# A change to a kernel

A Trainium2 kernel in raw Bass. Each change is traced through the code before it is run; then its result is given, and at the end why.

## The inputs

From the reference program:

~~~python
kernel_name = 'mk_cond_seq_d1_seqx_r2_5cddd0'
~~~

The reference program's inputs, by name, type and shape:

~~~text
x: float32 [64, 128, 512]
cond_1024: float32 [64, 512]
L0_cond_norm1_w: float32 [512]
L0_cond_film1_w: float32 [512, 1024]
L0_cond_film1_b: float32 [1024]
L0_cond_q_w: float32 [512, 512]
L0_cond_q_b: float32 [512]
L0_cond_k_w: float32 [512, 512]
L0_cond_k_b: float32 [512]
L0_cond_v_w: float32 [512, 512]
L0_cond_v_b: float32 [512]
L0_cond_proj_w: float32 [512, 512]
L0_cond_proj_b: float32 [512]
L0_cond_norm2_w: float32 [512]
L0_cond_film2_w: float32 [512, 1024]
L0_cond_film2_b: float32 [1024]
L0_cond_mlp_w1: float32 [512, 2048]
L0_cond_mlp_b1: float32 [2048]
L0_cond_mlp_w2: float32 [2048, 512]
L0_cond_mlp_b2: float32 [512]
~~~

## The kernel

This version passes the check below. Parts that the changes do not touch are left out, as marked.

~~~python
from contextlib import ExitStack
import concourse.bass as bass
from concourse import mybir
F32 = mybir.dt.float32
F32R = mybir.dt.float32r
ACT = mybir.ActivationFunctionType
ALU = mybir.AluOpType
AX_X = mybir.AxisListType.X
P = 128
EPS = 1e-6
GB = 4
TOK = GB * P
PAIR = 2 * TOK
KD = 4
D = KD * P
WARM_UP = 10
SBUF_BASE = 16512
RING = 8
WOUT = 8
SLOTS = 56
UP_ORDER = ("P1", "P6", "P7", "P5", "P2", "P4", "P3")
DOWN_ORDER = ("P1", "P5", "P6", "P7", "P2", "P4", "P3")
SPLIT_ORDER = ("P6", "P7", "P4", "P1", "P5", "P2", "P3")
PREP_ORDER = ("P1", "P2", "P4", "P5", "P6", "P7", "P3")
BANK = {"P1": 0, "P2": 0, "P6": 1, "P7": 2, "P4": 2, "P5": 3, "P3": 3}
FRESH = ("P1", "P6", "P7", "P5")
def column_map(KH):
    at, out = 0, {}
    for name, n in (("n1", KD), ("f1b", 2 * KD), ("bq", KD), ("bk", KD), ("bv", KD), ("bp", KD),
                    ("n2", KD), ("f2b", 2 * KD), ("b2", KD), ("b1", KH)):
        out[name] = (at, at + n)
        at += n
    return out
def split3(hi_a, lo_a, hi_b, lo_b):
    return ((hi_a, hi_b), (lo_a, hi_b), (hi_a, lo_b))
def tokens(b):
    return slice(b * P, (b + 1) * P)
def by_batch(a):
    return a.rearrange("p (b t) -> p b t", t=P)
def wait_used(engine, sem, uses):
    if uses > 0:
        engine.wait_ge(sem, uses)
def stream(p, phase, i):
    return 2 * SLOTS * p + SLOTS * phase + i
def cond_block_kernel(nc, x, xT, cols, bias_rows, condT, wqT, wkT, wq, wk, wvT, wp, wpT, f1w, f2w, w1, w2,
                      outT, x2T, wu, wd, rs, rs2):
    B, N, _ = x.shape
    H = w1.shape[1]
    KH = H // P
    HALF = KH // 2
    GROUPS = B // GB
    PAIRS = GROUPS // 2
    SCALE = float(D) ** -0.5
    ROOT_D = float(D) ** 0.5
    assert N == P and x.shape[2] == D and KH == 16 and GROUPS == 16
    LAST = GROUPS - 1
    CHUNKS = 2 * HALF // 2
# ... lines 58 to 66 left out
    with ExitStack() as ctx:
        def at(kb, name, shape, dt=F32):
            return nc.alloc_sbuf_tensor_at(name, shape, dt, offset=SBUF_BASE + int(kb * 1024))
        def sem(name):
            return ctx.enter_context(nc.semaphore(name))
        def sems(name, n):
            return [sem(f"{name}{i}") for i in range(n)]
        ring = [at(2 * r, f"ring{r}", [P, 2, 2, P], F32R) for r in range(RING)]
        x11, x12, x21, x22 = (at(16 + 16 * i, n, [P, HALF, TOK]) for i, n in enumerate(("x11", "x12", "x21", "x22")))
        stage_hi = [at(80 + 8 * r, f"stage_hi{r}", [P, 2, TOK], F32R) for r in range(2)]
        stage_lo = [at(84 + 8 * r, f"stage_lo{r}", [P, 2, TOK], F32R) for r in range(2)]
        sq_mlp = at(80, "sq_mlp", [P, KD, PAIR])
        sq_hi_mlp, sq_lo_mlp = at(84, "sq_hi_mlp", [P, PAIR], F32R), at(88, "sq_lo_mlp", [P, PAIR], F32R)
        hn = at(96, "hn", [P, KD, PAIR])
        op_at = {"P6": 112, "P4": 120, "P7": 128, "P1": 136, "P5": 144, "P2": 152, "P3": 160}
        op_hi = {q: at(kb, "op_hi_" + q, [P, 2, TOK], F32R) for q, kb in op_at.items()}
        op_lo = {q: at(kb + 4, "op_lo_" + q, [P, 2, TOK], F32R) for q, kb in op_at.items()}
        xres = at(168, "xres", [P, KD, PAIR])
        tmix_mlp = [at(168 + 4 * i, f"tmix{i}", [P, 2, TOK]) for i in range(3)]
# ... lines 86 to 90 left out
        def keep(name, shape, dt=F32):
            size = 4
            for n in shape[1:]:
                size *= n
            t = at(perm_at[0], name, shape, dt)
            perm_at[0] += -(-size // 32) * 32 / 1024
            return t
        film1, film2 = keep("film1", [P, 2 * KD, B]), keep("film2", [P, 2 * KD, B])
        vecs = keep("vecs", [P, cols.shape[1]])
        ident, ones_r = keep("ident", [P, P]), keep("ones_r", [P, P], F32R)
# ... lines 101 to 110 left out
                                      for i, n in enumerate(("qk_hi", "qk_lo", "vp_hi", "vp_lo")))
        h = [at(152, "h0", [P, KD, TOK]), at(48, "h1", [P, KD, TOK])]
        h_hi = [at(136, "h_hi0", [P, KD, TOK], F32R), at(56, "h_hi1", [P, KD, TOK], F32R)]
        h_lo = [at(144, "h_lo0", [P, KD, TOK], F32R), at(64, "h_lo1", [P, KD, TOK], F32R)]
        g, v = at(72, "g", [P, KD, TOK]), at(80, "v", [P, GB, D])
        probs, pT_sb = at(88, "probs", [P, GB, P]), at(90, "pT_sb", [P, TOK])
        key_bias, key_lo = at(92, "key_bias", [P, TOK]), at(92, "key_lo", [P, TOK], F32R)
        key_hi = at(94, "key_hi", [P, TOK], F32R)
        xT_in = [at(kb, f"xT_in{r}", [P, KD, TOK]) for r, kb in enumerate((168, 128, 176))]
        x_tok = at(160, "x_tok", [P, GB, D])
        norm1_row = [at(184 + 2 * r, f"norm1_row{r}", [P, TOK]) for r in range(2)]
        w1_src, w2_src = at(96, "w1_src", [P, KD, 2, 2 * P]), at(96, "w2_src", [P, 2, 2, D])
        w_sum = {q: at(104 + 2 * i, "w_sum" + q, [P, 2, 2, P]) for i, q in enumerate(("P5", "P6", "P7", "P3"))}
        w_out = [at(kb, f"w_out{r}", [P, 2, 2, 2, P], F32R)
                 for r, kb in enumerate((112, 116, 120, 124, 0, 4, 8, 12))]
        sq_attn = at(112, "sq_attn", [P, KD, PAIR])
        sq_hi_attn, sq_lo_attn = at(116, "sq_hi_attn", [P, PAIR], F32R), at(120, "sq_lo_attn", [P, PAIR], F32R)
        tmix_attn = [at(4 * i, f"tmix_attn{i}", [P, 2, TOK]) for i in range(3)]
        f1w_sb, f2w_sb = (at(0, n, [P, KD, 2 * D]) for n in ("f1w_sb", "f2w_sb"))
        wqT_sb, wkT_sb = at(96, "wqT_sb", [P, KD, D]), at(104, "wkT_sb", [P, KD, D])
        wq_hi, wq_lo, wk_hi, wk_lo = (at(112 + 8 * i, n, [P, KD, D], F32R)
                                      for i, n in enumerate(("wq_hi", "wq_lo", "wk_hi", "wk_lo")))
        wvT_sb, wp_sb = at(48, "wvT_sb", [P, KD, D]), at(56, "wp_sb", [P, KD, D])
# ... lines 134 to 138 left out
        psum = ctx.enter_context(nc.psum_tensor("psum", [P, 8, D], F32))
        ps = [psum[:, i, :] for i in range(8)]
        gv = [ps[2 * j] for j in range(KD)]
        score, pT, out_ps = ps[1], ps[3], (ps[5], ps[7])
# ... lines 143 to 145 left out
        def bank(q, s):
            return ps[2 * BANK[q] + s]
        def banks(q):
            return psum[:, 2 * BANK[q]:2 * BANK[q] + 2, :]
        sums_attn = (ps[3], ps[7])
        sums_mlp = (ps[1], ps[3])
        def col(name):
            return vecs[:, cmap[name][0]:cmap[name][1]]
        b11, b12 = hn[:, 0:2, 0:TOK], hn[:, 0:2, TOK:PAIR]
        b21, b22 = hn[:, 2:4, 0:TOK], hn[:, 2:4, TOK:PAIR]
        def tmix(m):
            return tmix_attn if m == 0 else tmix_mlp
        def op_source(m, q):
            t2, t3, t4 = tmix(m)
            return {"P1": b11, "P2": b21, "P3": b22, "P5": b12, "P6": t2[:], "P7": t3[:], "P4": t4[:]}[q]
        OPERANDS_AT = (0, 1, 6, 12, 13, 14, 22)
        down_source = {"P1": x11, "P5": x12, "P6": x12, "P7": x11, "P2": x21, "P4": x12, "P3": x22}
        def weight_blocks(c):
            if c < CHUNKS // 2:
                def view(k, r):
                    return w1_src[:, k:k + 2, r, :].rearrange("p t (j c) -> p j t c", c=P)
                return view(0, 0), view(2, 0), view(0, 1), view(2, 1)
            def view(r, d):
                return w2_src[:, :, r, d:d + 2 * P].rearrange("p j (t c) -> p j t c", c=P)
            return view(0, 0), view(1, 0), view(0, 2 * P), view(1, 2 * P)
        def x2_halves(n):
            return 32 * (n // 3 + 1)
# ... lines 173 to 189 left out
        x_scaled, h_done_dve, h_done_act, h_hi_done, h_lo_done, key_done = (
            sem(n) for n in ("x_scaled", "h_done_dve", "h_done_act", "h_hi_done", "h_lo_done", "key_done"))
        key_hi_done, key_lo_done, key_row_full, key_col_done, key_scaled_done, top_added = (
            sem(n) for n in ("key_hi_done", "key_lo_done", "key_row_full", "key_col_done", "key_scaled_done", "top_added"))
# ... lines 194 to 200 left out
        sq_done, sq_added, sq_hi_done, sq_lo_done, stat_full, stat_read, stat_loaded = (
            sem(n) for n in ("sq_done", "sq_added", "sq_hi_done", "sq_lo_done", "stat_full", "stat_read", "stat_loaded"))
        eps2_done, rstd2_done, rstd2_stored, row2_loaded = (
            sem(n) for n in ("eps2_done", "rstd2_done", "rstd2_stored", "row2_loaded"))
        hn_scaled, mod_dve, mod_act, mixed, op_hi_done, op_lo_done = (
            sem(n) for n in ("hn_scaled", "mod_dve", "mod_act", "mixed", "op_hi_done", "op_lo_done"))
# ... lines 207 to 216 left out
        def up_slot(p, jj, q):
            return stream(p, 0, 7 * jj + UP_ORDER.index(q)) + 1
        def down_slot(p, q):
            return stream(p, 1, HALF * DOWN_ORDER.index(q) + HALF - 1) + 1
# ... lines 221 to 223 left out
            def load_x_tok(m):
                wait_used(sp, summed, GB * m)
                sp.dma_start(x_tok[:], x_groups[m]).then_inc(x_tok_loaded, 16)
            def load_xT(m):
                sp.dma_start(xT_in[m % 3][:], xT_chunks[:, :, TOK * m:TOK * m + TOK]).then_inc(xT_loaded[m % 3], 16)
            def store_x2(m, half):
                sp.wait_ge(out_read, GB * m + 2 * half + 2)
                sp.dma_start(x2T_chunks[:, 2 * half:2 * half + 2, TOK * m:TOK * m + TOK],
                             xT_in[m % 3][:, 2 * half:2 * half + 2, :]).then_inc(x2_stored[m % 3], 16)
            def norm1_to_row(m):
                sp.wait_ge(rstd_done, m + 1)
                sp.dma_start(rs[m].rearrange("(p j) -> p j", p=P), rstd[:]).then_inc(rstd_stored, 16)
            def load_norm1_row(m):
                sp.wait_ge(rstd_stored, 16 * m + 16)
                sp.dma_start(norm1_row[m % 2][:], rs[m:m + 1, :].broadcast_to([P, TOK])).then_inc(row_loaded[m % 2], 16)
            def load_w_src(c):
                if c == 0:
                    sp.wait_ge(vp_full, KD)
                wait_used(sp, w_split, 7 * c)
                for r in range(2):
                    if c < CHUNKS // 2:
                        sp.dma_start(w1_src[:, :, r, :],
                                     w1_chunks[:, :, r, 2 * P * c:2 * P * c + 2 * P]).then_inc(w_src_loaded, 16)
                    else:
                        j = 2 * c - CHUNKS
                        sp.dma_start(w2_src[:, :, r, :], w2_chunks[:, j:j + 2, r, :]).then_inc(w_src_loaded, 16)
# ... lines 250 to 260 left out
            def load_hn_part(m, k):
                sp.dma_start(hn[:, k, :], x2T_chunks[:, k, PAIR * m:PAIR * m + PAIR]).then_inc(hn_loaded[k], 16)
            def hn_free(m, operands=7):
                if m == 0:
                    for r in range(WOUT):
                        sp.wait_ge(w_stored[r], 16 * (7 * CHUNKS // WOUT))
                else:
                    sp.wait_ge(op_lo_done, 7 * (m - 1) + operands)
                for n in (2 * m, 2 * m + 1):
                    sp.wait_ge(x2_stored[n % 3], x2_halves(n))
            def load_hn(m):
                hn_free(m)
                for k in range(KD):
                    load_hn_part(m, k)
            def spread_sums(m):
                sp.wait_ge(stat_read, 2 * m + 2)
                sp.dma_start(sumsq2[:], norm2_row[0:1, :].rearrange("o (p j) -> o p j", p=P)).then_inc(stat_loaded, 16)
            def norm2_to_row(m):
                sp.wait_ge(rstd2_done, m + 1)
                sp.dma_start(rs2[m].rearrange("(p j) -> p j", p=P), rstd2[:]).then_inc(rstd2_stored, 16)
            def load_norm2_row(m):
                sp.wait_ge(rstd2_stored, 16 * m + 16)
                sp.dma_start(norm2_row[:], rs2[m:m + 1, :].broadcast_to([P, PAIR])).then_inc(row2_loaded, 16)
            def load_slot(w):
                i = w % SLOTS
                if w == 0:
                    sp.wait_ge(op_lo_done, 3)
                if w >= RING:
                    sp.wait_ge(slot_done, w - RING + 1)
                src = wu if (w // SLOTS) % 2 == 0 else wd
                sp.dma_start(ring[w % RING][:].bitcast(F32).rearrange("p t h c -> p (t h c)"),
                             src[i]).then_inc(slot_loaded[w % RING], 16)
            def load_by_rows(w_sb, bias_sb, w, bias, loaded_sem):
                sp.dma_start(w_sb[:], w.rearrange("(k p) n -> p k n", p=P)).then_inc(loaded_sem, 16)
                sp.dma_start(bias_sb[:], bias_rows[bias:bias + 1, :].broadcast_to([P, D])).then_inc(loaded_sem, 16)
# ... lines 296 to 358 left out
            def store_out(p, rows, half, ready, count):
                sp.wait_ge(ready, count)
                t = PAIR * p + TOK * half
                sp.dma_start(outT_chunks[:, 2 * rows:2 * rows + 2, t:t + TOK],
                             xres[:, 2 * rows:2 * rows + 2, TOK * half:TOK * half + TOK]).then_inc(stored, 16)
# ... lines 364 to 415 left out
            def norm1(m):
                pool.wait_ge(summed, GB * m + GB)
                wait_used(pool, rstd_stored, 16 * m)
                nc.gpsimd.tensor_tensor(rstd[:], sumsq[:], eps_sum[:].broadcast_to([P, GB]),
                                        ALU.add).then_inc(eps_added, 1)
                pool.wait_ge(eps_added, m + 1)
                nc.gpsimd.tensor_tensor(rstd[:], rstd[:], minus_half[:].broadcast_to([P, GB]),
                                        ALU.pow).then_inc(rstd_done, 1)
            def norm2(m):
                pool.wait_ge(stat_loaded, 16 * m + 16)
                wait_used(pool, rstd2_stored, 16 * m)
                nc.gpsimd.tensor_tensor(rstd2[:], sumsq2[:], eps_sum[:].broadcast_to([P, 2 * GB]),
                                        ALU.add).then_inc(eps2_done, 1)
                pool.wait_ge(eps2_done, m + 1)
                nc.gpsimd.tensor_tensor(rstd2[:], rstd2[:], minus_half[:].broadcast_to([P, 2 * GB]),
                                        ALU.pow).then_inc(rstd2_done, 1)
            def sum_weights(c):
                a11, a12, a21, a22 = weight_blocks(c)
                s1, s2, s3, s4 = (w_sum[q][:] for q in ("P5", "P6", "P7", "P3"))
                pool.wait_ge(w_src_loaded, 32 * c + 32)
                nc.gpsimd.tensor_tensor(s1, a21, a22, ALU.add).then_inc(w_mixed, 1)
                nc.gpsimd.tensor_tensor(s3, a11, a21, ALU.subtract).then_inc(w_mixed, 1)
                pool.wait_ge(w_mixed, 4 * c + 1)
                nc.gpsimd.tensor_tensor(s2, s1, a11, ALU.subtract).then_inc(w_mixed, 1)
                pool.wait_ge(w_mixed, 4 * c + 3)
                nc.gpsimd.tensor_tensor(s4, a12, s2, ALU.subtract).then_inc(w_mixed, 1)
# ... lines 442 to 475 left out
        def _(pe):
            def product(bank_ap, steps, full):
                for t, (a, b) in enumerate(steps):
                    mm = pe.matmul(bank_ap, a, b, start=t == 0, stop=t == len(steps) - 1)
                if full is not None:
                    mm.then_inc(full, 1)
            def film_product(f, w, j):
                product(film_ps[f][:, j, :], [(w[:, k, tokens(j)], condT_sb[:, k, :]) for k in range(KD)],
                        film_full if j == 2 * KD - 1 else None)
            def weight_product(w, k, into, full, a_hi, a_lo, b_hi, b_lo):
                pe.wait_ge(weights_hi, 2 * (KD * w + k) + 2)
                pe.wait_ge(weights_lo, 2 * (KD * w + k) + 2)
                for c in range(KD):
                    for t, (a, b) in enumerate(split3(a_hi[:, k, tokens(c)], a_lo[:, k, tokens(c)],
                                                      b_hi[:, k, :], b_lo[:, k, :])):
                        mm = pe.matmul(into[c], a, b, start=k == 0 and t == 0, stop=k == KD - 1 and t == 2)
                    if k == KD - 1:
                        mm.then_inc(full, 1)
# ... lines 494 to 510 left out
            def v_product(n, b):
                p = n % 2
                pe.wait_ge(g_read, GB * n + b + 1)
                product(gv[b], [t for k in range(KD) for t in split3(
                    h_hi[p][:, k, tokens(b)], h_lo[p][:, k, tokens(b)], vp_hi[:, k, :], vp_lo[:, k, :])], v_full)
            def key_row(n):
                pe.wait_ge(key_hi_done, n + 1)
                pe.wait_ge(key_lo_done, n + 1)
                wait_used(pe, pT_read, n)
                product(pT, [(ones_r[:], key_hi[:]), (ones_r[:], key_lo[:])], key_row_full)
            def scores(n):
                pe.wait_ge(g_read, GB * n + GB)
                wait_used(pe, exp_done, GB * n)
                for b in range(GB):
                    product(score_b[:, b, :],
                            [(g[:, k, tokens(b)], h[n % 2][:, k, tokens(b)]) for k in range(KD)],
                            scored if b == GB - 1 else None)
            def transpose_probs(n):
                pe.wait_ge(probs_scaled, n + 1)
                wait_used(pe, pT_read, n)
                for b in range(GB):
                    mm = pe.transpose(pT[:, tokens(b)], probs[:, b, :], ident[:])
                mm.then_inc(pT_full, 1)
            def output(n, d):
                if d == 0:
                    pe.wait_ge(pT_read, n + 1)
                    pe.wait_ge(v_read, GB * n + GB)
                wait_used(pe, out_read, GB * n + d - 1)
                for b in range(GB):
                    mm = pe.matmul(out_ps[d % 2][:, tokens(b)], v[:, b, tokens(d)], pT_sb[:, tokens(b)],
                                   start=True, stop=True)
                mm.then_inc(out_full, 1)
            def sum_features(m, hi, lo, into):
                pe.wait_ge(sq_hi_done, m + 1)
                pe.wait_ge(sq_lo_done, m + 1)
                for f in range(2):
                    t = slice(TOK * f, TOK * f + TOK)
                    product(into[f], [(ones_r[:], hi[:, t]), (ones_r[:], lo[:, t])], stat_full if f == 1 else None)
            def up(p, jj, q):
                s, w = jj % 2, stream(p, 0, 7 * jj + UP_ORDER.index(q))
                if jj == 0:
                    pe.wait_ge(op_lo_done, 7 * p + SPLIT_ORDER.index(q) + 1)
                if q in FRESH:
                    if jj < 2 and p > 0:
                        pe.wait_ge({"P1": down_c11, "P6": down_u2, "P7": down_c21, "P5": down_c12}[q], p)
                    elif jj >= 2:
                        pe.wait_ge({"P1": gelu11, "P6": up_u2, "P7": up_c21, "P5": up_c12}[q], HALF * p + jj - 1)
                    if q == "P1" and jj == 3 and p < PAIRS - 1:
                        pe.wait_ge(stat_read, 2 * p + 4)
                else:
                    pe.wait_ge({"P2": up_p1_copied, "P4": up_v, "P3": up_c22}[q], HALF * p + jj + 1)
                pe.wait_ge(slot_loaded[w % RING], 16 * (w // RING + 1))
                a, to = ring[w % RING], bank(q, s)
                steps = [t for kt in range(2) for t in split3(a[:, kt, 0, :], a[:, kt, 1, :],
                                                              op_hi[q][:, kt, :], op_lo[q][:, kt, :])]
                for t, (wt, b) in enumerate(steps):
                    mm = pe.matmul(to, wt, b, start=q in FRESH and t == 0, stop=t == len(steps) - 1,
                                   skip_group_check=True)
                mm.then_inc(slot_done, 1)
            def down(p, q, ss):
                i = DOWN_ORDER.index(q)
                st = 28 * p + 4 * i + ss
                w = stream(p, 1, HALF * i + 2 * ss)
                r = st % 2
                if ss == 0:
                    if q in FRESH:
                        pe.wait_ge({"P1": gelu11, "P5": up_c12, "P6": up_u2, "P7": up_c21}[q], HALF * p + HALF)
                    else:
                        pe.wait_ge({"P2": down_p1_copied, "P4": down_v, "P3": down_c22}[q], p + 1)
                pe.wait_ge(hi_done, st + 1)
                for e in range(2):
                    pe.wait_ge(slot_loaded[(w + e) % RING], 16 * ((w + e) // RING + 1))
                    a = ring[(w + e) % RING]
                    for dt in range(2):
                        for part in range(2):
                            mm = pe.matmul(bank(q, dt), a[:, dt, part, :], stage_hi[r][:, e, :],
                                           start=q in FRESH and ss == 0 and e == 0 and part == 0, stop=False,
                                           skip_group_check=True)
                mm.then_inc(hi_used, 1)
                pe.wait_ge(lo_done, st + 1)
                for e in range(2):
                    a = ring[(w + e) % RING]
                    for dt in range(2):
                        mm = pe.matmul(bank(q, dt), a[:, dt, 0, :], stage_lo[r][:, e, :], start=False,
                                       stop=ss == 3 and e == 1, skip_group_check=True)
                    mm.then_inc(slot_done, 1)
# ... lines 597 to 614 left out
            for n in range(GROUPS):
# ... lines 616 to 621 left out
                v_product(n, 0)
                scores(n)
                v_product(n, 1)
                if n == 11:
                    pe.wait_ge(out_read, GB * n)
                    pe.wait_ge(bias_done, n + 1)
                    sum_features(0, sq_hi_attn, sq_lo_attn, sums_attn)
                v_product(n, 2)
                if n == 10:
                    pe.wait_ge(loaded["f2w"], 16)
                    pe.wait_ge(out_read, GB * n)
                    for j in range(2 * KD):
                        film_product(1, f2w_sb, j)
# ... lines 635 to 653 left out
            for p in range(PAIRS):
                for jj in range(HALF):
                    for q in UP_ORDER:
                        if p == 0 and jj == 0 and q in ("P1", "P6"):
                            continue
                        if p == 0 and jj == 1 and q in ("P5", "P7"):
                            pe.wait_ge(out_read, GB * GROUPS - (q == "P7"))
                        up(p, jj, q)
                        if q == "P6" and jj == 2 and p < PAIRS - 1:
                            pe.wait_ge(gelu11, HALF * p + 2)
                            pe.wait_ge(up_u2, HALF * p + 2)
                            sum_features(p + 1, sq_hi_mlp, sq_lo_mlp, sums_mlp)
                for q in DOWN_ORDER:
                    for ss in range(4):
                        down(p, q, ss)
        @block.scalar
        def _(act):
            def sum_squares(m):
                act.wait_ge(x_tok_loaded, 16 * m + 16)
                wait_used(act, rstd_done, m)
                for b in range(GB):
                    nc.scalar.activation(x_tok[:, b, :], x_tok[:, b, :], ACT.Square,
                                         accum_out=sumsq[:, b:b + 1]).then_inc(summed, 1)
            def modulate(m, k):
                act.wait_ge(x_scaled, KD * m + k + 1)
                for b in range(GB):
                    at_b = h[m % 2][:, k, tokens(b)]
                    c = GB * m + b
                    last = nc.scalar.activation(at_b, at_b, ACT.Identity, bias=film1[:, KD + k, c:c + 1],
                                                scale=film1[:, k, c:c + 1])
                last.then_inc(h_done_act, 1)
            def h_high(m, k):
                if k < 2:
                    act.wait_ge(h_done_dve, 2 * m + k + 1)
                else:
                    act.wait_ge(h_done_act, 2 * m + k - 1)
                nc.scalar.copy(h_hi[m % 2][:, k, :], h[m % 2][:, k, :]).then_inc(h_hi_done, 1)
            def key_high(n):
                act.wait_ge(key_done, KD * n + KD)
                wait_used(act, key_row_full, n)
                nc.scalar.copy(key_hi[:], key_bias[:]).then_inc(key_hi_done, 1)
            def keep_g(n, j):
                act.wait_ge(g_full, GB * n + j + 1)
                nc.scalar.activation(g[:, j, :], gv[j], ACT.Identity, bias=wk_bq[:, j:j + 1]).then_inc(g_read, 1)
            def keep_v(n, b):
                act.wait_ge(v_full, GB * n + b + 1)
                nc.scalar.copy(v[:, b, :], gv[b]).then_inc(v_read, 1)
            def qk_high(c):
                act.wait_ge(prod_full, c + 1)
                nc.scalar.copy(qk_hi[:, c, :], gv[c]).then_inc(prod_hi, 1)
            def vp_high(c):
                act.wait_ge(vp_full, c + 1)
                nc.scalar.copy(vp_hi[:, c, :], vp_ps[c]).then_inc(vp_hi_done, 1)
            def squares_of_pair(m, into, ks=range(KD)):
                for k in ks:
                    act.wait_ge(hn_loaded[k], 16 * m + 16)
                    nc.scalar.activation(into[:, k, :], hn[:, k, :], ACT.Square).then_inc(sq_done, 1)
            def sums_high(m, squares, hi):
                act.wait_ge(sq_added, 3 * m + 3)
                nc.scalar.copy(hi[:], squares[:, 0, :]).then_inc(sq_hi_done, 1)
            def keep_sums(m, source):
                act.wait_ge(stat_full, m + 1)
                wait_used(act, hn_scaled, KD * m)
                for f in range(2):
                    nc.scalar.copy(norm2_row[0:1, TOK * f:TOK * f + TOK], source[f][0:1, :]).then_inc(stat_read, 1)
            def modulate_pair(m, k):
                act.wait_ge(hn_scaled, KD * m + k + 1)
                for b in range(2 * GB):
                    at_b, c = hn[:, k, tokens(b)], 2 * GB * m + b
                    last = nc.scalar.activation(at_b, at_b, ACT.Identity, bias=film2[:, KD + k, c:c + 1],
                                                scale=film2[:, k, c:c + 1])
                last.then_inc(mod_act, 1)
            def operand_high(m, q):
                act.wait_ge(mixed, 4 * m + {"P6": 2, "P7": 3}.get(q, 4))
                nc.scalar.copy(op_hi[q][:], op_source(m, q)).then_inc(op_hi_done, 1)
            def gelu(sem_done, into, jj, source, tile):
                nc.scalar.activation(into[:, jj, :], source, ACT.Gelu,
                                     bias=col("b1")[:, tile:tile + 1]).then_inc(sem_done, 1)
            def gelu_12(p, jj):
                act.wait_ge(up_c12, HALF * p + jj + 1)
                gelu(gelu12, x12, jj, x12[:, jj, :], jj)
            def stage_high(st):
                p, i, ss = st // 28, st % 28 // 4, st % 4
                q = DOWN_ORDER[i]
                if st >= 2:
                    act.wait_ge(hi_used, st - 1)
                    act.wait_ge(lo_done, st - 1)
                ready, count = {"P1": (gelu11, 2), "P5": (x_t1, 2), "P6": (x_t2, 1), "P7": (x_t3, 1), "P2": (gelu21, 2),
                                "P4": (x_t4, 1), "P3": (gelu22, 2)}[q]
                act.wait_ge(ready, count * (4 * p + ss + 1))
                nc.scalar.copy(stage_hi[st % 2][:], down_source[q][:, 2 * ss:2 * ss + 2, :]).then_inc(hi_done, 1)
            for k in range(KD):
                if k == 2:
                    sum_squares(0)
                act.wait_ge(qk_loaded[k], 32)
                for hi, src in ((wq_hi, wqT_sb), (wk_hi, wkT_sb)):
                    nc.scalar.copy(hi[:, k, :], src[:, k, :]).then_inc(weights_hi, 1)
            for k in range(KD):
                act.wait_ge(vp_loaded[k], 32)
                for hi, src in ((wv_hi, wvT_sb), (wp_hi, wp_sb)):
                    nc.scalar.copy(hi[:, k, :], src[:, k, :]).then_inc(weights_hi, 1)
            for c in range(KD):
                qk_high(c)
# ... lines 757 to 768 left out
            for n in range(GROUPS):
# ... lines 770 to 807 left out
                act.wait_ge(pT_full, n + 1)
                nc.scalar.copy(pT_sb[:], pT).then_inc(pT_read, 1)
                if n < LAST:
                    keep_g(n + 1, 0)
                    if n == 9:
                        squares_of_pair(0, sq_attn, (0, 1))
                    keep_g(n + 1, 1)
                    key_high(n + 1)
                    if n == 9:
                        squares_of_pair(0, sq_attn, (2, 3))
                    if n == 10:
                        sums_high(0, sq_attn, sq_hi_attn)
            for p in range(PAIRS):
                more = p < PAIRS - 1
                for jj in range(HALF):
                    s, at_step = jj % 2, HALF * p + jj + 1
                    act.wait_ge(slot_done, up_slot(p, jj, "P1"))
                    if jj >= 2:
                        act.wait_ge(up_u2, at_step - 2)
                    nc.scalar.copy(p1_copy[:, s, :], bank("P1", s)).then_inc(up_p1_copied, 1)
                    if jj > 0:
                        gelu_12(p, jj - 1)
# ... lines 830 to 833 left out
                        stage_high(28 * p + 1)
                    act.wait_ge(up_c22, at_step)
                    gelu(gelu22, x22, jj, x22[:, jj, :], HALF + jj)
                    if jj == 0 and more:
                        squares_of_pair(p + 1, sq_mlp)
                    if jj == 1 and more:
                        sums_high(p + 1, sq_mlp, sq_hi_mlp)
                    if jj in (5, 6) and more:
                        modulate_pair(p + 1, 2 * (jj - 5))
                    act.wait_ge(slot_done, up_slot(p, jj, "P2"))
                    gelu(gelu11, x11, jj, bank("P2", s), jj)
                    act.wait_ge(up_c21, at_step)
                    gelu(gelu21, x21, jj, x21[:, jj, :], HALF + jj)
                gelu_12(p, HALF - 1)
                for k in range(28):
# ... lines 849 to 853 left out
                    if k == 3:
                        act.wait_ge(slot_done, down_slot(p, "P1"))
                        nc.scalar.copy(p1_copy[:], banks("P1")).then_inc(down_p1_copied, 1)
                    if 17 <= k < 21:
                        rows, half = ((1, 1), (0, 1), (1, 0), (0, 0))[k - 17]
# ... lines 859 to 864 left out
        def _(dve):
            def qk_low(c):
                dve.wait_ge(prod_hi, c + 1)
                dve.tensor_tensor(qk_lo[:, c, :], gv[c], qk_hi[:, c, :].bitcast(F32),
                                  ALU.subtract).then_inc(prod_lo, 1)
            def vp_low(c):
                dve.wait_ge(vp_hi_done, c + 1)
                dve.tensor_tensor(vp_lo[:, c, :], vp_ps[c], vp_hi[:, c, :].bitcast(F32),
                                  ALU.subtract).then_inc(vp_lo_done, 1)
            def film_coefs(f, film, bias, norm_w):
                dve.wait_ge(film_full, f + 1)
                for k in range(KD):
                    dve.tensor_scalar(film[:, k, :], film_ps[f][:, k, :], one_plus[:, f, k:k + 1],
                                      col(norm_w)[:, k:k + 1], ALU.add, ALU.mult)
                    last = dve.tensor_scalar(film[:, KD + k, :], film_ps[f][:, KD + k, :],
                                             col(bias)[:, KD + k:KD + k + 1], None, ALU.add)
                last.then_inc(film_read, 1)
            def weights_low(w, k, a_sb, a_hi, a_lo, b_sb, b_hi, b_lo):
                dve.wait_ge(weights_hi, 2 * (KD * w + k) + 2)
                for src, hi, lo in ((a_sb, a_hi, a_lo), (b_sb, b_hi, b_lo)):
                    dve.tensor_tensor(lo[:, k, :], src[:, k, :], hi[:, k, :].bitcast(F32),
                                      ALU.subtract).then_inc(weights_lo, 1)
            def scale_x(m):
                dve.wait_ge(xT_loaded[m % 3], 16 * (m // 3) + 16)
                dve.wait_ge(row_loaded[m % 2], 16 * (m // 2) + 16)
                for k in range(KD):
                    dve.scalar_tensor_tensor(by_batch(h[m % 2][:, k, :]), by_batch(xT_in[m % 3][:, k, :]), ROOT_D,
                                             by_batch(norm1_row[m % 2][:]), ALU.mult, ALU.mult).then_inc(x_scaled, 1)
            def modulate(m, k):
                dve.wait_ge(x_scaled, KD * m + k + 1)
                for b in range(GB):
                    at_b, c = h[m % 2][:, k, tokens(b)], GB * m + b
                    last = dve.tensor_scalar(at_b, at_b, film1[:, k, c:c + 1], film1[:, KD + k, c:c + 1],
                                             ALU.mult, ALU.add)
                last.then_inc(h_done_dve, 1)
            def h_low(m, k):
                dve.wait_ge(h_hi_done, KD * m + k + 1)
                dve.tensor_tensor(h_lo[m % 2][:, k, :], h[m % 2][:, k, :], h_hi[m % 2][:, k, :].bitcast(F32),
                                  ALU.subtract).then_inc(h_lo_done, 1)
            def key_terms(n):
                hn_, kb = h[n % 2], key_bias
                wait_used(dve, key_row_full, n)
                dve.wait_ge(h_done_act, 2 * n + 2)
                dve.wait_ge(h_done_dve, 2 * n + 2)
                dve.tensor_scalar(kb[:], hn_[:, 0, :], wq_bk[:, 0:1], bq_bk[:], ALU.mult, ALU.add).then_inc(key_done, 1)
                for k in range(1, KD):
                    dve.wait_ge(key_done, KD * n + k)
                    dve.scalar_tensor_tensor(kb[:], hn_[:, k, :], wq_bk[:, k:k + 1], kb[:], ALU.mult,
                                             ALU.add).then_inc(key_done, 1)
            def key_low(n):
                dve.wait_ge(key_hi_done, n + 1)
                dve.tensor_tensor(key_lo[:], key_bias[:], key_hi[:].bitcast(F32), ALU.subtract).then_inc(key_lo_done, 1)
            def key_column(n):
                dve.wait_ge(key_row_full, n + 1)
                wait_used(dve, pT_full, n)
                for b in range(GB):
                    dve.tensor_tensor_reduce(probs[:, b, :], pT[:, tokens(b)], ident[:], 1.0, 0.0, ALU.mult, ALU.add,
                                             key_col[:, b:b + 1]).then_inc(key_col_done, 1)
                dve.wait_ge(key_col_done, GB * n + GB)
                dve.tensor_scalar(key_scaled[:], key_col[:], SCALE, None, ALU.mult).then_inc(key_scaled_done, 1)
            def add_output(n, d):
                dve.wait_ge(out_full, GB * n + d + 1)
                at_d = xT_in[n % 3][:, d, :]
                dve.scalar_tensor_tensor(at_d, out_ps[d % 2], attn_col[:, d:d + 1], at_d, ALU.add,
                                         ALU.add).then_inc(out_read, 1)
            def add_squares(m, squares):
                dve.wait_ge(sq_done, KD * m + 4)
                dve.tensor_tensor(squares[:, 0, :], squares[:, 0, :], squares[:, 1, :], ALU.add).then_inc(sq_added, 1)
                dve.tensor_tensor(squares[:, 2, :], squares[:, 2, :], squares[:, 3, :], ALU.add).then_inc(sq_added, 1)
                dve.wait_ge(sq_added, 3 * m + 2)
                dve.tensor_tensor(squares[:, 0, :], squares[:, 0, :], squares[:, 2, :], ALU.add).then_inc(sq_added, 1)
            def sums_low(m, squares, hi, lo):
                dve.wait_ge(sq_hi_done, m + 1)
                dve.tensor_tensor(lo[:], squares[:, 0, :], hi[:].bitcast(F32), ALU.subtract).then_inc(sq_lo_done, 1)
            def scale_pair(m, ks):
                dve.wait_ge(row2_loaded, 16 * m + 16)
                for k in ks:
                    dve.scalar_tensor_tensor(by_batch(hn[:, k, :]), by_batch(hn[:, k, :]), ROOT_D,
                                             by_batch(norm2_row[:]), ALU.mult, ALU.mult).then_inc(hn_scaled, 1)
            def modulate_pair(m, k):
                dve.wait_ge(hn_scaled, KD * m + k + 1)
                for b in range(2 * GB):
                    at_b, c = hn[:, k, tokens(b)], 2 * GB * m + b
                    last = dve.tensor_scalar(at_b, at_b, film2[:, k, c:c + 1], film2[:, KD + k, c:c + 1],
                                             ALU.mult, ALU.add)
                last.then_inc(mod_dve, 1)
            def mix_t1(m):
                dve.wait_ge(mod_act, 2 * m + 1)
                dve.wait_ge(mod_dve, 2 * m + 1)
                dve.tensor_tensor(b12, b12, b11, ALU.subtract).then_inc(mixed, 1)
            def mix_t2(m):
                dve.wait_ge(mod_act, 2 * m + 2)
                dve.wait_ge(mod_dve, 2 * m + 2)
                dve.wait_ge(mixed, 4 * m + 1)
                if m == 1:
                    for n in (LAST - 1, LAST):
                        dve.wait_ge(x2_stored[n % 3], x2_halves(n))
                if m > 1:
                    dve.wait_ge(stored, 64 * (m - 1))
                dve.tensor_tensor(tmix(m)[0][:], b22, b12, ALU.subtract).then_inc(mixed, 1)
            def mix_t3(m):
                dve.wait_ge(mixed, 4 * m + 2)
                dve.tensor_tensor(tmix(m)[1][:], tmix(m)[0][:], b11, ALU.subtract).then_inc(mixed, 1)
            def mix_t4(m):
                dve.wait_ge(mixed, 4 * m + 2)
                dve.tensor_tensor(tmix(m)[2][:], b21, tmix(m)[0][:], ALU.subtract).then_inc(mixed, 1)
            def operand_low(m, q):
                dve.wait_ge(op_hi_done, 7 * m + SPLIT_ORDER.index(q) + 1)
                dve.tensor_tensor(op_lo[q][:], op_source(m, q), op_hi[q][:].bitcast(F32),
                                  ALU.subtract).then_inc(op_lo_done, 1)
            def bias_column(w_sb, bias_sb, into, loaded_sem, done):
                dve.wait_ge(loaded_sem, 32)
                for k in range(KD):
                    dve.tensor_tensor_reduce(w_sb[:, k, :], w_sb[:, k, :], bias_sb[:], 1.0, 0.0, ALU.mult, ALU.add,
                                             into[:, k:k + 1]).then_inc(done, 1)
            dve.wait_ge(loaded["vecs"], 16)
            dve.tensor_tensor_reduce(bq_bk_terms[:], col("bq"), col("bk"), 1.0, 0.0, ALU.mult, ALU.add,
                                     bq_bk[:]).then_inc(bq_bk_done, 1)
            for f, b in enumerate(("f1b", "f2b")):
                dve.tensor_scalar(one_plus[:, f, :], col(b)[:, 0:KD], 1.0, None, ALU.add).then_inc(one_plus_done, 1)
            for k in range(KD):
                weights_low(0, k, wqT_sb, wq_hi, wq_lo, wkT_sb, wk_hi, wk_lo)
# ... lines 987 to 1010 left out
            for n in range(GROUPS):
# ... lines 1012 to 1015 left out
                if n < LAST:
                    wait_used(dve, scored, n)
                    scale_x(n + 1)
                    modulate(n + 1, 0)
                    modulate(n + 1, 1)
                if n == 11:
                    sums_low(0, sq_attn, sq_hi_attn, sq_lo_attn)
                if n == 13:
                    scale_pair(0, (3,))
                if n == 14:
                    modulate_pair(0, 3)
                if n == LAST:
                    mix_t4(0)
# ... lines 1029 to 1033 left out
                dve.wait_ge(top_done, n + 1)
                dve.tensor_tensor(top[:], top[:], key_col[:], ALU.add).then_inc(top_added, 1)
                dve.wait_ge(top_added, n + 1)
                dve.wait_ge(key_scaled_done, n + 1)
                dve.scalar_tensor_tensor(exp_bias[:], top[:], -SCALE, key_scaled[:], ALU.mult,
                                         ALU.add).then_inc(bias_done, 1)
                if n == 0:
                    bias_column(wpT_sb, bv_row, attn_col, wpT_loaded, wp_bv_done)
                    dve.wait_ge(wp_bv_done, KD)
                    dve.tensor_tensor(attn_col[:], attn_col[:], col("bp"), ALU.add).then_inc(attn_col_done, 1)
                dve.wait_ge(exp_done, GB * n + GB)
                dve.reciprocal(rden[:], den[:]).then_inc(rden_done, 1)
# ... lines 1046 to 1070 left out
            add_output(LAST, 3)
            def join_up(sem_done, into, q, s, other):
                dve.tensor_tensor(into, bank(q, s), other[:, s, :], ALU.add).then_inc(sem_done, 1)
            def turn_12(p, jj):
                dve.wait_ge(gelu12, HALF * p + jj + 1)
                dve.wait_ge(gelu11, HALF * p + jj + 1)
                dve.tensor_tensor(x12[:, jj, :], x12[:, jj, :], x11[:, jj, :], ALU.subtract).then_inc(x_t1, 1)
            def stage_low(st):
                p, i, ss = st // 28, st % 28 // 4, st % 4
                dve.wait_ge(hi_done, st + 1)
                if st >= 2:
                    dve.wait_ge(slot_done, stream((st - 2) // 28, 1, 2 * ((st - 2) % 28) + 2))
                dve.tensor_tensor(stage_lo[st % 2][:], down_source[DOWN_ORDER[i]][:, 2 * ss:2 * ss + 2, :],
                                  stage_hi[st % 2][:].bitcast(F32), ALU.subtract).then_inc(lo_done, 1)
            def turn(sem_done, into, a, b, ss, own, own_count):
                dve.wait_ge(own, own_count)
                at_s = slice(2 * ss, 2 * ss + 2)
                dve.tensor_tensor(into[:, at_s, :], a[:, at_s, :], b[:, at_s, :], ALU.subtract).then_inc(sem_done, 1)
            def join_down(p, q, sem_done, into, other):
                dve.wait_ge(slot_done, down_slot(p, q))
                dve.tensor_tensor(into, banks(q), other, ALU.add).then_inc(sem_done, 1)
            def add_residual(p, into, other, i):
                dve.wait_ge(b2_added, 8 * p + 2 * i + 2)
                dve.tensor_tensor(into, other[:], into, ALU.add).then_inc(pre_added, 1)
            c11, c12, c21, c22 = (xres[:, 2 * r:2 * r + 2, TOK * f:TOK * f + TOK] for r in range(2) for f in range(2))
            T4_AT = (16, 17, 18, 20)
            for p in range(PAIRS):
                more = p < PAIRS - 1
                for jj in range(HALF):
# ... lines 1100 to 1121 left out
                        stage_low(28 * p + 1)
                        if more:
                            mix_t2(p + 1)
                    dve.wait_ge(slot_done, up_slot(p, jj, "P4"))
                    join_up(up_c21, x21[:, jj, :], "P4", s, u2)
                    if jj == 1 and more:
                        sums_low(p + 1, sq_mlp, sq_hi_mlp, sq_lo_mlp)
                    dve.wait_ge(slot_done, up_slot(p, jj, "P3"))
                    join_up(up_c12, x12[:, jj, :], "P3", s, u2)
                    if jj == 0 and more:
                        add_squares(p + 1, sq_mlp)
                if more:
                    mix_t3(p + 1)
# ... lines 1135 to 1172 left out
def kernel(**inputs):
# ... lines 1174 to 1176 left out
    def get(name):
        return np.asarray(inputs["L0_cond_" + name])
    def columns(v):
        return v.reshape(-1, P).T
# ... lines 1181 to 1194 left out
    args = [nc.dram_tensor(k, v.shape, mybir.dt.from_np(v.dtype), kind="ExternalInput").ap()
# ... lines 1196 to 1198 left out
    outT = nc.dram_tensor("out_dram", flat, F32, kind="ExternalOutput").ap()
    def scratch(name, dims):
        return nc.dram_tensor(name, dims, F32, kind="Internal").ap()
# ... lines 1202 to 1207 left out
~~~

## The check

Each version is built for the chip and then run in the instruction-level simulator with its race detector on. The run must end, and the outputs must be finite and agree with the reference within bounds. A version can fail by a data race, a semaphore race, a deadlock, NaN or inf, wrong values, a read of memory that it has not written, or a refusal by the build. The simulator fills memory that was never written with NaN and refuses most reads of bytes that still belong to an earlier tile. The race detector takes semaphore waits and drains, with what follows from them, as order. Queue order serves between TensorE's matmuls and transposes, except in the row-tile case below; on another engine it does not order a compute instruction's write after an earlier compute instruction's read, whatever the distance. It also counts as data races, when nothing orders them, two engines on one PSUM bank and 32-partition quadrant, reads included; two matmuls from different row tiles of one tiling mode into one bank and quadrant; and two Pool instructions in which different Q7 cores both read or both write the same 16 partitions, the cores being counted from each operand's start partition. A wait on an engine's compute instruction covers its earlier compute instructions. Most reads of SBUF or PSUM bytes last written under another tensor's name are refused, padding included.

## Change 1, to the kernel above

~~~diff
--- before.py
+++ after.py
@@ -7,6 +7,7 @@
 ALU = mybir.AluOpType
 AX_X = mybir.AxisListType.X
 P = 128
+HALF_P = 64
 EPS = 1e-6
 GB = 4
 TOK = GB * P
@@ -76,7 +77,7 @@
         stage_hi = [at(80 + 8 * r, f"stage_hi{r}", [P, 2, TOK], F32R) for r in range(2)]
         stage_lo = [at(84 + 8 * r, f"stage_lo{r}", [P, 2, TOK], F32R) for r in range(2)]
         sq_mlp = at(80, "sq_mlp", [P, KD, PAIR])
-        sq_hi_mlp, sq_lo_mlp = at(84, "sq_hi_mlp", [P, PAIR], F32R), at(88, "sq_lo_mlp", [P, PAIR], F32R)
+        sq_halves_mlp = at(84, "sq_halves_mlp", [P, PAIR], F32R)
         hn = at(96, "hn", [P, KD, PAIR])
         op_at = {"P6": 112, "P4": 120, "P7": 128, "P1": 136, "P5": 144, "P2": 152, "P3": 160}
         op_hi = {q: at(kb, "op_hi_" + q, [P, 2, TOK], F32R) for q, kb in op_at.items()}
@@ -114,8 +115,8 @@
         h_lo = [at(144, "h_lo0", [P, KD, TOK], F32R), at(64, "h_lo1", [P, KD, TOK], F32R)]
         g, v = at(72, "g", [P, KD, TOK]), at(80, "v", [P, GB, D])
         probs, pT_sb = at(88, "probs", [P, GB, P]), at(90, "pT_sb", [P, TOK])
-        key_bias, key_lo = at(92, "key_bias", [P, TOK]), at(92, "key_lo", [P, TOK], F32R)
-        key_hi = at(94, "key_hi", [P, TOK], F32R)
+        key_bias = at(92, "key_bias", [P, TOK])
+        key_halves = at(94, "key_halves", [P, TOK], F32R)
         xT_in = [at(kb, f"xT_in{r}", [P, KD, TOK]) for r, kb in enumerate((168, 128, 176))]
         x_tok = at(160, "x_tok", [P, GB, D])
         norm1_row = [at(184 + 2 * r, f"norm1_row{r}", [P, TOK]) for r in range(2)]
@@ -124,7 +125,7 @@
         w_out = [at(kb, f"w_out{r}", [P, 2, 2, 2, P], F32R)
                  for r, kb in enumerate((112, 116, 120, 124, 0, 4, 8, 12))]
         sq_attn = at(112, "sq_attn", [P, KD, PAIR])
-        sq_hi_attn, sq_lo_attn = at(116, "sq_hi_attn", [P, PAIR], F32R), at(120, "sq_lo_attn", [P, PAIR], F32R)
+        sq_halves_attn = at(116, "sq_halves_attn", [P, PAIR], F32R)
         tmix_attn = [at(4 * i, f"tmix_attn{i}", [P, 2, TOK]) for i in range(3)]
         f1w_sb, f2w_sb = (at(0, n, [P, KD, 2 * D]) for n in ("f1w_sb", "f2w_sb"))
         wqT_sb, wkT_sb = at(96, "wqT_sb", [P, KD, D]), at(104, "wkT_sb", [P, KD, D])
@@ -517,7 +518,7 @@
                 pe.wait_ge(key_hi_done, n + 1)
                 pe.wait_ge(key_lo_done, n + 1)
                 wait_used(pe, pT_read, n)
-                product(pT, [(ones_r[:], key_hi[:]), (ones_r[:], key_lo[:])], key_row_full)
+                product(pT, [(ones_r[:], key_halves[:])], key_row_full)
             def scores(n):
                 pe.wait_ge(g_read, GB * n + GB)
                 wait_used(pe, exp_done, GB * n)
@@ -540,12 +541,12 @@
                     mm = pe.matmul(out_ps[d % 2][:, tokens(b)], v[:, b, tokens(d)], pT_sb[:, tokens(b)],
                                    start=True, stop=True)
                 mm.then_inc(out_full, 1)
-            def sum_features(m, hi, lo, into):
+            def sum_features(m, halves, into):
                 pe.wait_ge(sq_hi_done, m + 1)
                 pe.wait_ge(sq_lo_done, m + 1)
                 for f in range(2):
                     t = slice(TOK * f, TOK * f + TOK)
-                    product(into[f], [(ones_r[:], hi[:, t]), (ones_r[:], lo[:, t])], stat_full if f == 1 else None)
+                    product(into[f], [(ones_r[:], halves[:, t])], stat_full if f == 1 else None)
             def up(p, jj, q):
                 s, w = jj % 2, stream(p, 0, 7 * jj + UP_ORDER.index(q))
                 if jj == 0:
@@ -625,7 +626,7 @@
                 if n == 11:
                     pe.wait_ge(out_read, GB * n)
                     pe.wait_ge(bias_done, n + 1)
-                    sum_features(0, sq_hi_attn, sq_lo_attn, sums_attn)
+                    sum_features(0, sq_halves_attn, sums_attn)
                 v_product(n, 2)
                 if n == 10:
                     pe.wait_ge(loaded["f2w"], 16)
@@ -662,7 +663,7 @@
                         if q == "P6" and jj == 2 and p < PAIRS - 1:
                             pe.wait_ge(gelu11, HALF * p + 2)
                             pe.wait_ge(up_u2, HALF * p + 2)
-                            sum_features(p + 1, sq_hi_mlp, sq_lo_mlp, sums_mlp)
+                            sum_features(p + 1, sq_halves_mlp, sums_mlp)
                 for q in DOWN_ORDER:
                     for ss in range(4):
                         down(p, q, ss)
@@ -689,9 +690,9 @@
                     act.wait_ge(h_done_act, 2 * m + k - 1)
                 nc.scalar.copy(h_hi[m % 2][:, k, :], h[m % 2][:, k, :]).then_inc(h_hi_done, 1)
             def key_high(n):
-                act.wait_ge(key_done, KD * n + KD)
+                act.wait_ge(key_done, (KD + 1) * n + KD + 1)
                 wait_used(act, key_row_full, n)
-                nc.scalar.copy(key_hi[:], key_bias[:]).then_inc(key_hi_done, 1)
+                nc.scalar.copy(key_halves[0:HALF_P, :], key_bias[0:HALF_P, :]).then_inc(key_hi_done, 1)
             def keep_g(n, j):
                 act.wait_ge(g_full, GB * n + j + 1)
                 nc.scalar.activation(g[:, j, :], gv[j], ACT.Identity, bias=wk_bq[:, j:j + 1]).then_inc(g_read, 1)
@@ -708,9 +709,9 @@
                 for k in ks:
                     act.wait_ge(hn_loaded[k], 16 * m + 16)
                     nc.scalar.activation(into[:, k, :], hn[:, k, :], ACT.Square).then_inc(sq_done, 1)
-            def sums_high(m, squares, hi):
-                act.wait_ge(sq_added, 3 * m + 3)
-                nc.scalar.copy(hi[:], squares[:, 0, :]).then_inc(sq_hi_done, 1)
+            def sums_high(m, squares, halves):
+                act.wait_ge(sq_added, 4 * m + 4)
+                nc.scalar.copy(halves[0:HALF_P, :], squares[0:HALF_P, 0, :]).then_inc(sq_hi_done, 1)
             def keep_sums(m, source):
                 act.wait_ge(stat_full, m + 1)
                 wait_used(act, hn_scaled, KD * m)
@@ -816,7 +817,7 @@
                     if n == 9:
                         squares_of_pair(0, sq_attn, (2, 3))
                     if n == 10:
-                        sums_high(0, sq_attn, sq_hi_attn)
+                        sums_high(0, sq_attn, sq_halves_attn)
             for p in range(PAIRS):
                 more = p < PAIRS - 1
                 for jj in range(HALF):
@@ -837,7 +838,7 @@
                     if jj == 0 and more:
                         squares_of_pair(p + 1, sq_mlp)
                     if jj == 1 and more:
-                        sums_high(p + 1, sq_mlp, sq_hi_mlp)
+                        sums_high(p + 1, sq_mlp, sq_halves_mlp)
                     if jj in (5, 6) and more:
                         modulate_pair(p + 1, 2 * (jj - 5))
                     act.wait_ge(slot_done, up_slot(p, jj, "P2"))
@@ -903,17 +904,19 @@
                                   ALU.subtract).then_inc(h_lo_done, 1)
             def key_terms(n):
                 hn_, kb = h[n % 2], key_bias
-                wait_used(dve, key_row_full, n)
                 dve.wait_ge(h_done_act, 2 * n + 2)
                 dve.wait_ge(h_done_dve, 2 * n + 2)
                 dve.tensor_scalar(kb[:], hn_[:, 0, :], wq_bk[:, 0:1], bq_bk[:], ALU.mult, ALU.add).then_inc(key_done, 1)
                 for k in range(1, KD):
-                    dve.wait_ge(key_done, KD * n + k)
+                    dve.wait_ge(key_done, (KD + 1) * n + k)
                     dve.scalar_tensor_tensor(kb[:], hn_[:, k, :], wq_bk[:, k:k + 1], kb[:], ALU.mult,
                                              ALU.add).then_inc(key_done, 1)
+                dve.wait_ge(key_done, (KD + 1) * n + KD)
+                dve.tensor_tensor(kb[0:HALF_P, :], kb[0:HALF_P, :], kb[HALF_P:P, :], ALU.add).then_inc(key_done, 1)
             def key_low(n):
                 dve.wait_ge(key_hi_done, n + 1)
-                dve.tensor_tensor(key_lo[:], key_bias[:], key_hi[:].bitcast(F32), ALU.subtract).then_inc(key_lo_done, 1)
+                dve.tensor_tensor(key_halves[HALF_P:P, :], key_bias[0:HALF_P, :], key_halves[0:HALF_P, :].bitcast(F32),
+                                  ALU.subtract).then_inc(key_lo_done, 1)
             def key_column(n):
                 dve.wait_ge(key_row_full, n + 1)
                 wait_used(dve, pT_full, n)
@@ -931,11 +934,15 @@
                 dve.wait_ge(sq_done, KD * m + 4)
                 dve.tensor_tensor(squares[:, 0, :], squares[:, 0, :], squares[:, 1, :], ALU.add).then_inc(sq_added, 1)
                 dve.tensor_tensor(squares[:, 2, :], squares[:, 2, :], squares[:, 3, :], ALU.add).then_inc(sq_added, 1)
-                dve.wait_ge(sq_added, 3 * m + 2)
+                dve.wait_ge(sq_added, 4 * m + 2)
                 dve.tensor_tensor(squares[:, 0, :], squares[:, 0, :], squares[:, 2, :], ALU.add).then_inc(sq_added, 1)
-            def sums_low(m, squares, hi, lo):
+                dve.wait_ge(sq_added, 4 * m + 3)
+                dve.tensor_tensor(squares[0:HALF_P, 0, :], squares[0:HALF_P, 0, :], squares[HALF_P:P, 0, :],
+                                  ALU.add).then_inc(sq_added, 1)
+            def sums_low(m, squares, halves):
                 dve.wait_ge(sq_hi_done, m + 1)
-                dve.tensor_tensor(lo[:], squares[:, 0, :], hi[:].bitcast(F32), ALU.subtract).then_inc(sq_lo_done, 1)
+                dve.tensor_tensor(halves[HALF_P:P, :], squares[0:HALF_P, 0, :], halves[0:HALF_P, :].bitcast(F32),
+                                  ALU.subtract).then_inc(sq_lo_done, 1)
             def scale_pair(m, ks):
                 dve.wait_ge(row2_loaded, 16 * m + 16)
                 for k in ks:
@@ -1019,7 +1026,7 @@
                     modulate(n + 1, 0)
                     modulate(n + 1, 1)
                 if n == 11:
-                    sums_low(0, sq_attn, sq_hi_attn, sq_lo_attn)
+                    sums_low(0, sq_attn, sq_halves_attn)
                 if n == 13:
                     scale_pair(0, (3,))
                 if n == 14:
@@ -1125,7 +1132,7 @@
                     dve.wait_ge(slot_done, up_slot(p, jj, "P4"))
                     join_up(up_c21, x21[:, jj, :], "P4", s, u2)
                     if jj == 1 and more:
-                        sums_low(p + 1, sq_mlp, sq_hi_mlp, sq_lo_mlp)
+                        sums_low(p + 1, sq_mlp, sq_halves_mlp)
                     dve.wait_ge(slot_done, up_slot(p, jj, "P3"))
                     join_up(up_c12, x12[:, jj, :], "P3", s, u2)
                     if jj == 0 and more:
~~~

### Trace

1. The diff, hunk by hunk:
   - It adds `HALF_P = 64`.
   - `sq_hi_mlp` (84 KiB) and `sq_lo_mlp` (88 KiB) become `sq_halves_mlp` at 84, [128, 1024] F32R.
   - `key_lo` (92) and `key_hi` (94) become `key_halves` at 94, [128, 512] F32R. `key_bias` stays at 92.
   - `sq_hi_attn` (116) and `sq_lo_attn` (120) become `sq_halves_attn` at 116.
   - `key_row` and `sum_features` issue one matmul per output in place of two, into `pT` (ps[3]) and `into[f]`. Two call sites follow.
   - `key_high` waits for `(KD + 1) * n + KD + 1` and copies partitions 0-63.
   - `sums_high` waits for `4 * m + 4` and copies partitions 0-63. Its two call sites follow.
   - `key_terms` loses `wait_used(dve, key_row_full, n)`, renumbers `key_done` and adds a fold of partitions 64-127 onto 0-63.
   - `key_low` writes partitions 64-127 of `key_halves`.
   - `add_squares` renumbers `sq_added` and adds a fold. `sums_low` writes partitions 64-127, with two call sites changed.

2. Space. Each new tensor sits at an offset that an old one held. `sq_halves_mlp` takes 1024*4 = 4096 bytes, 84 to 88. `key_halves` takes 2048 bytes, 94 to 96. Nothing grows.

3. `key_done` counts. `key_terms(n)` now increments once from `tensor_scalar`, three times from the k loop and once from the fold, so five per group.
   - n = 0: the loop waits for 1, 2 and 3, the fold for 4, and `key_high(0)` for 5.
   - n = 7: the base is 35, the loop waits for 36 to 38, the fold for 39, and ACT for 40.
   - n = 15: the base is 75, and ACT waits for 80.
   
   Every increment comes from VectorE, and each printed wait matches. Whether a left-out line waits on `key_done` cannot be seen.

4. `sq_added` counts. `add_squares(m)` increments twice, then once, then once for the fold, so four.
   - m = 0: waits for 2 and 3, and ACT for 4.
   - m = 3: the base is 12, waits for 14 and 15, and ACT for 16.
   - m = 7: the base is 28, and ACT waits for 32.
   
   The fold reads `squares[:, 0, :]` after its producer through `dve.wait_ge(sq_added, 4 * m + 3)`. The same engine's write is therefore ordered by a semaphore.

5. Overlap of `sq_halves_mlp` with `sq_mlp`. `sq_mlp` covers 80 to 96, k = 0 is 80-84 and k = 1 is 84-88. The halves tensor lies over k = 1. That row's last read is the first add of `add_squares`, which has completed once `sq_added` is at 4m+2, and ACT writes the halves only after 4m+4. `sq_attn` at 112 and `sq_halves_attn` at 116 have the same layout. No live row is overwritten.

6. Are all 128 partitions of the halves tensors written before the matmul? `nc.scalar.copy(key_halves[0:HALF_P, :], ...)` writes 0-63 under that name, and `key_low` writes 64-127 under that name. `key_row` waits for `key_hi_done` and `key_lo_done` at n+1. `sum_features` waits for `sq_hi_done` and `sq_lo_done` at m+1. The `sq_halves` writers cover the same two halves, so no byte is unwritten.

7. Values. With ones as the stationary operand, the matmul sums 128 partitions. The old form summed hi plus lo over all partitions. The new form sums hi of the folded 64 plus lo of the folded 64 on the other 64 partitions, which is the same total. `start=True` and `stop=True` both hold in a one-step `product`, so the bank is overwritten.

8. The removed wait `wait_used(dve, key_row_full, n)`. It used to protect `key_lo`, which shared address 92 with `key_bias`, from being overwritten while TensorE read it.
   - `key_bias` is now read only by VectorE and by `key_high` on ACT. The PE reads `key_halves`, at 94.
   - Could `key_terms(n)` write `key_bias` before `key_high(n-1)` has read it? `key_low(n-1)` waits for `key_hi_done` at n, and it precedes on the VectorE queue.
   - Could it write before the VectorE read in `key_low(n-1)` ends? `key_column(n-1)` begins with `dve.wait_ge(key_row_full, n)`. That product follows PE's wait on `key_lo_done` at n, so the read is covered if `key_column(n-1)` is issued before `key_terms(n)`.
   - The call sites are in left-out lines. `top[:] + key_col` in iteration n needs `key_col` of that group, which fits that order. The placement is not shown, so this stays a small open risk.

9. Writes to `key_halves`. ACT waits for `key_row_full` at n before rewriting 0-63. `key_low(n)` waits for `key_hi_done` at n+1, which follows that wait on ACT, so 64-127 are also free. The squares halves are rewritten only after several later stages, and `sums_low` waits for `sq_hi_done`.

10. Operand legality of `key_low` and `sums_low`. Inputs are `key_bias[0:HALF_P, :]` and `key_halves[0:HALF_P, :]`, both starting at partition 0. The output starts at 64. The two inputs agree, and no printed rule forbids an output in another quadrant. `sums_low` has the same form.

11. Operand legality of the folds. The line is `dve.tensor_tensor(kb[0:HALF_P, :], kb[0:HALF_P, :], kb[HALF_P:P, :], ALU.add)`.
   - `kb` is `key_bias`, which is in SBUF.
   - The first input starts at partition 0, quadrant 0. The second starts at partition 64, quadrant 2.
   - Both are tensor inputs in SBUF, and their start partitions differ.
   
   The Trainium skill, on the VectorE page, states that the compiler back end compares the start partitions of the SBUF inputs of `tensor_tensor` and refuses the instruction with NCC_IBIR297 when they differ. Neither operand is in PSUM, which would have escaped the comparison.

12. The second fold, `squares[0:HALF_P, 0, :]` with `squares[HALF_P:P, 0, :]`, has the same starts, 0 and 64, both in SBUF. It is issued for `sq_attn` and for `sq_mlp`. Does any existing line do the same? The other printed `tensor_tensor` lines take inputs from partition 0 in both operands, so nothing printed shows such a pair accepted.

13. The hang rule on the same page. A fold is an instruction with two SBUF inputs in different quadrants, so a later VectorE instruction with no wait between could hang the chip. This would arise only if the build accepted the instruction.

14. Weighing. The counts, the overlap, the written bytes and the arithmetic close. The unplaced `key_terms` against `key_column` is a possible risk only. The folds are certain on every schedule and are met at the build, before anything runs. The forecast is that the build refuses the `tensor_tensor` folds because their two SBUF inputs start at partitions 0 and 64.

Verdict before the run: the build refuses it (chance of passing: 8 in 100).

### Result

The version failed with a data race.

~~~text
RaceCondition: Serialization hazard (Vector (DVE) instruction with SBUF inputs in different quadrants then Vector (DVE) read through the second SBUF read interface): the earlier instruction is DVE instruction #611 and engine DVE is only synchronized with DVE instructions through #610 when the current instruction issues; the earlier instruction's two SBUF tensor inputs start in different quadrants (groups of 32 partitions), the current one has two SBUF tensor inputs or may run in a two-port perf mode (trn2: and reads a quadrant of the earlier one's second input), and the engine does not wait until it is empty before any instruction after the earlier one, the current one included: it can hang.
Earlier instruction:
I-17031 : DVE TensorTensor wait:S[key_done]>=69 out=[dt.float32@key_bias_127_set:[[512, 64], [1, 512]]] in=[dt.float32@key_bias_127_set:[[512, 64], [1, 512]], dt.float32@key_bias_127_set+32768:[[512, 64], [1, 512]]] op=AluOpType.add  update:S[key_done]++1
Current instruction:
I-17033 : DVE TensorScalarPtr wait:S[row2_loaded]>=16 out=[dt.float32@hn_67_set:[[4096, 128], [1, 1024]]] in=[dt.float32@hn_67_set:[[4096, 128], [1, 1024]], 22.627416997969522, dt.float32@norm2_row_89_set:[[1024, 128], [1, 1024]]] op0=AluOpType.mult reverse0=False op1=AluOpType.mult reverse1=False apply_transpose=False is_tensor_scalar_addr=False is_scalar_tensor_tensor=True is_tensor_tensor_scan=False negate_second_output=False  update:S[hn_scaled]++1
~~~

## Trying a fix

Step 13 found this fault. The fold with `key_done` wait 69 (group 13) is DVE #611, and the `scale_pair` instruction reading `hn` and `norm2_row` is the current one, synchronized only through #610. VectorE must wait for each fold before continuing, so the `squares` fold needs this too.

~~~diff
--- before.py
+++ after.py
@@ -914,4 +914,5 @@
                 dve.wait_ge(key_done, (KD + 1) * n + KD)
                 dve.tensor_tensor(kb[0:HALF_P, :], kb[0:HALF_P, :], kb[HALF_P:P, :], ALU.add).then_inc(key_done, 1)
+                dve.wait_ge(key_done, (KD + 1) * n + KD + 1)
             def key_low(n):
                 dve.wait_ge(key_hi_done, n + 1)
@@ -940,4 +941,5 @@
                 dve.tensor_tensor(squares[0:HALF_P, 0, :], squares[0:HALF_P, 0, :], squares[HALF_P:P, 0, :],
                                   ALU.add).then_inc(sq_added, 1)
+                dve.wait_ge(sq_added, 4 * m + 4)
             def sums_low(m, squares, halves):
                 dve.wait_ge(sq_hi_done, m + 1)
~~~

Each fold raises its semaphore to exactly the count now awaited, `5n + 5` or `4m + 4`, so no later VectorE instruction is exposed to it, and no other engine is needed to satisfy the wait. No count or address changes. The risk left is a second fault hidden by the first: an unseen wait on `key_done`, or the write of `key_bias` after the removed wait. The run reached group 13 without either, so a pass is likely. Chance of passing: 87 in 100.

The patched version passed the check.

The run confirms that the version passes with both waits; it was not run on a chip. The patch cures the fault and keeps both folds. The second wait was not tested alone: the message names only the `key_bias` fold, and the instructions that follow the `squares` fold are partly in left-out lines, so that this fold needs a wait of its own is not shown. "VectorE must wait for each fold" is too strong: a DRAIN or a held instruction after the fold, up to and including the later read, would also serve.

## Why change 1 failed

The Trainium skill's VectorE page gives the deciding rule: an instruction whose two SBUF inputs start in different quadrants can hang with a later one that reads, through the second SBUF interface, a quadrant of the first one's second input, unless a wait on the first, a DRAIN or a held instruction comes between, or the later one is itself held. Before the change neither fold existed, so these lines needed no such wait. By the page's model a chip could hang as well; not run.

The trace in hindsight. Step 11 gave the page's rule correctly, but the conclusion that step 14 drew from it was wrong. Step 14 forecast that the build refuses the "`tensor_tensor` folds because their two SBUF inputs start at partitions 0 and 64". The page does state NCC_IBIR297, but this check's build accepted the folds, and the patched version keeps both. No run on a chip is shown.

Step 13 named the real rule and then left it: "This would arise only if the build accepted the instruction." It never looked for a wait after each fold or for a following instruction with two SBUF inputs. In the printed code nothing in `key_terms` or `add_squares` follows its fold, and `scale_pair` waits only for `row2_loaded`. Which instruction comes next in the stream could not be read from the printed code, but the missing wait was visible.

Step 14 also left the hazard of step 13 out of its weighing. The counts of steps 3 and 4 hold on recount.

To carry over. When a change adds a VectorE instruction whose two SBUF inputs start in different quadrants, check every later VectorE instruction that reads, through the second SBUF interface, a quadrant of its second input. A wait on the first instruction, a DRAIN or a held instruction must come between the two, or the later one must itself be held.
